# A change to a kernel

A Trainium2 kernel in raw Bass. Each change is traced through the code before it is run; then its result is given, and at the end why.

## The inputs

The reference program's inputs, by name, type and shape:

~~~text
x: float32 [1250, 512]
src: int32 [41250]
dst: int32 [41250]
L0_gnn_W1_rel: float32 [512, 512]
L0_gnn_b1: float32 [512]
L0_gnn_W1_root: float32 [512, 512]
L0_gnn_W2_rel: float32 [512, 512]
L0_gnn_b2: float32 [512]
L0_gnn_W2_root: float32 [512, 512]
L0_ffn_Wr: float32 [512, 8]
L0_ffn_W1: float32 [8, 512, 256]
L0_ffn_b1: float32 [8, 256]
L0_ffn_W2: float32 [8, 256, 512]
L0_ffn_b2: float32 [8, 512]
~~~

## The kernel

This version passes the check below. Parts that the changes do not touch are left out, as marked.

~~~python
import concourse.bass as bass
from concourse import mybir
from contextlib import ExitStack
import itertools
F32, I32, BF16 = mybir.dt.float32, mybir.dt.int32, mybir.dt.bfloat16
ALU, ACT, AX = mybir.AluOpType, mybir.ActivationFunctionType, mybir.AxisListType
P = 128
N, E, D = 1250, 41250, 512
C = D // P
NX, F = 8, 256
FC = F // P
CAP = 512
NQ = -(-N // P)
NS = NQ * P
LIGHT = N - (NQ - 1) * P
SHADOW = P - LIGHT
DROWS = 125
DLEN = E // DROWS
SLOTS = 12
MAXR = 64
FLYING = 3
LW = MAXR + 8
RUN = LW
ZERO = N
TROWS = N + 1 + P
BIG = 3.4028235e38
TOP = 3.3895313892515355e38
EPS = 1e-5
PAIR = 2
SUBS = SLOTS // PAIR
LAP = 2 * SUBS
SPANS = ((0, LIGHT), (P, NS))
SHIFTS = (28, 24, 20, 16, 12, 8, 4, 0)
NEWTON = 3
RSQRT = 4 + 2 * NEWTON
J = P // NX
NC = 10
CN = N // NC
KP = 2
TC = NC * KP
PAIRS = TC // 2
LCAP = 40
LPAD = LCAP + 16
FIXED = 5
MINP = 2 * (FIXED + 1)
NEG = -3e38
PARTS = ((0, 112), (112, CN))
HPARTS = ((0, 1), (1, 2), (2, 4), (4, 6), (6, 8), (8, NC))
HGROUP = [i for i, (lo, hi) in enumerate(HPARTS) for _ in range(lo, hi)]
HEAVY = 3
GROUPS = ((0, 4), (4, 8), (8, NQ))
FIRST = 2
DOWN = 5
class Chain:
    def __init__(self, eng, sem):
        self.eng, self.sem, self.n = eng, sem, 0
    def do(self, ins):
        ins.then_inc(self.sem, 1)
        self.n += 1
        return self.n
    def link(self, ins):
        n = self.do(ins)
        self.eng.wait_ge(self.sem, n)
        return n
def build(nc, x, src, dst, w1_rel, b1, w1_root, w2_rel, b2, w2_root, wr, fw1, fb1, fw2, fb2, out):
    with ExitStack() as ctx:
        def sb(name, shape, dt=F32):
            return ctx.enter_context(nc.sbuf_tensor(name, shape, dt))
        def ps(name, shape, dt=F32):
            return ctx.enter_context(nc.psum_tensor(name, shape, dt))
        def sem(name):
            return ctx.enter_context(nc.semaphore(name))
        def dram(name, shape, dt=F32):
            return nc.dram_tensor(name, shape, dt, kind="Internal").ap()
# ... lines 75 to 80 left out
        ttd = dram("ttd", (NQ, TC * P), BF16)
# ... lines 82 to 87 left out
        idx1 = weights[:, 4 * C * D + NC * 3 * D // 2:4 * C * D + NX * C * F].bitcast(I32)
# ... lines 89 to 107 left out
        ident, ones = sb("ident", [P, P]), sb("ones", [P, P])
        nident, npcol = sb("nident", [P, P], BF16), sb("npcol", [P, 1])
        LT = sb("LT", [P, NS])
        rest_of = LT[:, 0:NQ * LW].rearrange("p (q k) -> p q k", q=NQ)
        left = LT[:, NQ * LW:NQ * (LW + LPAD)].rearrange("p (q k) -> p q k", q=NQ)
        ldiff = weights[:, 8 * C * D:8 * C * D + NQ * LPAD].rearrange("p (q k) -> p q k", q=NQ)
        slots = [sb(f"slots{u}", [P, TC * P // 2]) for u in range(2)]
        sel = [m[:, :].bitcast(BF16).rearrange("p (k m) -> p k m", k=TC) for m in slots]
# ... lines 116 to 137 left out
        stage = weights[:, 12 * C * D - (NC + 2) * D:12 * C * D - 2 * D].rearrange("p (c d) -> p c d", c=NC)
# ... lines 139 to 184 left out
        meta1 = sb("meta1", [1, 2 * NQ + 1], I32)
        both1 = sb("both1", [1, NQ], I32)
        evens, nvalid, base = sb("evens", [NQ, 2], I32), sb("nvalid", [P, NQ]), sb("base", [P, NC])
        fbk, fb2_ = sb("fbk", [P, NQ]), sb("fb2_", [P, NQ])
# ... lines 189 to 191 left out
        over, good, goodi = sb("over", [NQ, 2]), sb("good", [P, 1]), sb("goodi", [1, 1], I32)
# ... lines 193 to 214 left out
        wtok = sb("wtok", [P, NQ, NX])
        prow = ps("prow", [P, 3 * 512])
        pt0, pt1, pg = (prow[:, 512 * i:512 * i + 512] for i in range(3))
        pp = [ps("pp0", [P, 2, 512]), ps("pp1", [P, 2, 512])]
        ph, po = ([pp[i][:, u, :] for u in range(2)] for i in range(2))
        pl = ps("pl", [P, 512])
        names = """x dst small dnx gt gfree gedge gmax edge general w fw fw2 tab src dstf rec recs xs
            ready done fin rT rTe aT aTe gn h sc xin x2 xn nT nTe lg lge xns bn rc ra b2s hc hh hr hm hl nmx exp
            apart_s warm apart_g apart_v out add neg bits bias pairs pa merge mask
            li gr xt xte hb ge ob oe du dg dd dy xo bp wy""".split()
        S = {n: sem("s_" + n) for n in names}
        s_gather = [[sem(f"s_gather{l}_{j}") for j in range(LAP)] for l in range(2)]
        s_ic = [[sem(f"s_ic{l}_{b}") for b in range(2)] for l in range(2)]
        s_sel, s_hot = ([sem(f"{n}{u}") for u in range(2)] for n in ("s_sel", "s_hot"))
        s_rows = [sem(f"s_rows{q}") for q in range(NQ)]
        s_run = [sem(f"s_run{q}") for q in range(NQ)]
        s_hx = [sem(f"s_hx{i}") for i in range(len(HPARTS))]
        s_w1 = [sem(f"s_w1_{e}") for e in range(NX)]
        s_rowsin = [sem(f"s_rowsin{i}") for i in range(3)]
        v, a, t, g, s = nc.vector, nc.scalar, nc.tensor, nc.gpsimd, nc.sync
        cv, ca, ct, cg = (Chain(e, sem(n)) for e, n in ((v, "c_vec"), (a, "c_act"), (t, "c_pe"), (g, "c_pool")))
        def after(eng, chain, n):
            eng.wait_ge(chain.sem, n)
# ... lines 238 to 257 left out
        def select(m, op, base, pat, mult, fill):
            return cg.do(g.affine_select(out=m, in_=m, compare_op=op, fill=fill, base=base, pattern=pat,
                                         channel_multiplier=mult))
# ... lines 261 to 290 left out
        zeros = zrow.bitcast(BF16).unsqueeze(1)
        a.dma_start(hot[CN:CN + 1, :, 0, :], negrow.unsqueeze(1).to_broadcast([1, NC, D])).then_inc(S["neg"], 16)
        a.dma_start(hot[CN:CN + 1, :, 1:3, :].rearrange("p c w d -> p c (w d)"), zeros.to_broadcast([1, NC, 2 * D]))\
            .then_inc(S["neg"], 16)
        for r in range(CN + 1, P):
            a.dma_start(hot[r:r + 1, :, :, :].rearrange("p c w d -> p (c w d)").rearrange("p (i d) -> p i d", d=2 * D),
                        zeros.to_broadcast([1, 3 * NC // 2, 2 * D])).then_inc(S["neg"], 16)
        after(a, cg, n_ident)
        n_nident = ca.do(a.activation(nident[:, :], ident[:, :], ACT.Copy, scale=-1.0))
# ... lines 300 to 309 left out
        HQ = NQ // 2
        xc = x.rearrange("(c p) d -> p c d", p=CN)
        for lo, hi in PARTS:
            s.dma_start(big_x[lo:hi, 0:HQ, :], xc[lo:hi, 0:HQ, :]).then_inc(S["x"], 16)
        s.wait_ge(s_rows[NQ - 1], 16)
        for lo, hi in PARTS:
            s.dma_start(big_x[lo:hi, HQ:NQ, :], xc[lo:hi, HQ:NQ, :]).then_inc(S["x"], 16)
        for i, w in enumerate((w1_rel, w1_root, w2_rel, w2_root)):
            s.dma_start(wraw[:, i, :, :], w.rearrange("(c p) i -> p c i", p=P)).then_inc(S["w"], 16)
# ... lines 319 to 360 left out
        def spread(col, diagf):
            return v.tensor_tensor(diagf.rearrange("p (q k) -> p q k", q=NQ),
                                   ident[:, :].unsqueeze(1).to_broadcast([P, NQ, P]),
                                   col.unsqueeze(2).to_broadcast([P, NQ, P]), ALU.mult)
        def row_on_all(col, diagf):
            after(t, cv, cv.do(spread(col, diagf)))
            return [ct.do(t.matmul(prow[:, i:i + 512], ones[:, :], diagf[:, i:i + 512], start=True, stop=True))
                    if i + 512 <= NS else
                    ct.do(t.matmul(prow[:, i:NS], ones[:, :], diagf[:, i:NS], start=True, stop=True))
                    for i in range(0, NS, 512)]
# ... lines 371 to 412 left out
        for i, first in enumerate((2, 1, 0)):
            s.dma_start(recs[:, 1 + 3 * i:4 + 3 * i, :], ranked[:, first:NQ - 1:3, :]).then_inc(S["recs"], 16)
        s.dma_start(k0i[:, :], recd[N - SHADOW - 1:N - SHADOW, 2:3].to_broadcast([P, 1])).then_inc(S["recs"], 16)
        after(a, cg, n_neg)
        after(a, cv, n_mean)
# ... lines 418 to 423 left out
        for lo, hi in PARTS:
# ... lines 425 to 449 left out
        n_low = {}
        def middle(c):
            b = (pt0, pt1, pg)[c % 3]
            if c >= 3:
                after(t, ca, n_low[c - 3])
            after(t, ca, n_high[c])
            ct.do(t.matmul(b[0:CN, :], ident[0:CN, 0:CN], big_x[0:CN, c, :], start=True, stop=False))
            after(a, ct, ct.do(t.matmul(b[0:CN, :], nident[0:CN, 0:CN], hot[0:CN, c, 0, :], start=False, stop=True)))
            n_mid[c] = ca.do(a.activation(hot[0:CN, c, 1, :], b[0:CN, :], ACT.Copy))
        def low(c):
            b = (pt0, pt1, pg)[c % 3]
            after(t, ca, n_mid[c])
            ct.do(t.matmul(b[0:CN, :], ident[0:CN, 0:CN], big_x[0:CN, c, :], start=True, stop=False))
            ct.do(t.matmul(b[0:CN, :], nident[0:CN, 0:CN], hot[0:CN, c, 0, :], start=False, stop=False))
            after(a, ct, ct.do(t.matmul(b[0:CN, :], nident[0:CN, 0:CN], hot[0:CN, c, 1, :], start=False, stop=True)))
            n_low[c] = ca.do(a.activation(hot[0:CN, c, 2, :], b[0:CN, :], ACT.Copy))
# ... lines 466 to 488 left out
        for q in range(NQ):
            g.indirect_dma_start(runs[:, q, :], None, srcp,
                                 bass.IndirectOffsetOnAxis(starti[:, q:q + 1], 1)).then_inc(s_run[q], 16)
        def input_rows(qs):
            for q in qs:
                g.indirect_dma_start(xs[q], None, x, bass.IndirectOffsetOnAxis(nodei[:, q:q + 1], 0)).then_inc(S["xin"], 16)
        def first_rows(qs):
            for q in qs:
                g.indirect_dma_start(own_row[q], None, tab1,
                                     bass.IndirectOffsetOnAxis(nodei[:, q:q + 1], 0)).then_inc(S["xs"], 16)
        cv.do(v.memset(half3[:, :], 1.5))
        cv.link(v.tensor_scalar(k0s[:, :], shm[:, :], 2.0, -1.0, ALU.mult, ALU.add))
        cv.link(v.tensor_scalar(cap[:, :], k0s[:, :], BIG, None, ALU.mult))
        after(v, cg, n_iota)
        cv.do(v.tensor_copy(pcol[:, :], jji[:, :]))
        n_npcol = cv.do(v.tensor_scalar(npcol[:, :], jji[:, :], -1.0, None, ALU.mult))
        cv.do(v.tensor_scalar(pos[:, :], sdeg[:, :], 0.0, None, ALU.is_gt))
        n_nodei = cv.do(v.tensor_copy(nodei[:, :], node[:, :]))
        after(g, cv, n_nodei)
        input_rows(range(HQ, NQ))
        g.wait_ge(S["tab"], n_tab)
        first_rows(range(HQ, NQ))
        cv.link(v.tensor_tensor(within[:, :, :], kio.unsqueeze(1).to_broadcast([P, NQ, RUN]),
                                scnt[:, :].unsqueeze(2).to_broadcast([P, NQ, RUN]), ALU.is_lt))
        cv.link(v.tensor_copy(nodef[:, :], node[:, :]))
        cv.link(v.tensor_scalar(k0s[:, :], pcol[:, :], float(ZERO + 1), None, ALU.add))
        cv.link(v.tensor_tensor(k0s[:, :], k0s[:, :], nodef[:, 0:1], ALU.subtract))
        cv.link(v.tensor_scalar(k0s[:, :], k0s[:, :], shm[:, :], None, ALU.mult))
        cv.link(v.tensor_tensor(nodef[:, 0:1], nodef[:, 0:1], k0s[:, :], ALU.add))
        n_nodeo = cv.do(v.tensor_copy(nodeo[:, :], nodef[:, :]))
        cv.do(v.memset(left[:, :, :], 0.0))
        for lo, hi in ((0, HQ), (HQ, NQ)):
# ... lines 521 to 575 left out
        def sorted_left(qs):
            n = {q: n_taken for q in qs}
            for it in range(LCAP // 8):
                for q in qs:
                    after(v, cv, n[q])
                    n[q] = cv.do(v.max(out=left[:, q, 8 * it:8 * it + 8], in_=rest_of[:, q, 0:MAXR]))
                if it + 1 < LCAP // 8:
                    for q in qs:
                        after(v, cv, n[q])
                        n[q] = cv.do(v.match_replace(out=rest_of[:, q, :], in_to_replace=left[:, q, 8 * it:8 * it + 8],
                                                     in_values=rest_of[:, q, :], imm_value=0.0))
        def differences(lo, hi):
            after(v, cv, cv.n)
            cv.link(v.tensor_tensor(ldiff[:, lo:hi, :], left[:, lo:hi, :],
                                    fbk[:, lo:hi].unsqueeze(2).to_broadcast([P, hi - lo, LPAD]), ALU.subtract))
            return cv.do(v.scalar_tensor_tensor(ldiff[:, lo:hi, :], left[:, lo:hi, :], 0.0, ldiff[:, lo:hi, :],
                                                ALU.is_gt, ALU.mult))
# ... lines 593 to 606 left out
                                     tloc[:, h * NQ // 2:(h + 1) * NQ // 2, :].rearrange("p q k -> p (q k)"), ident[:, :]))
        low(NC - 1)
        after(a, ct, n_tt)
        n_bits = ca.do(a.activation(tbits[0:NQ * TC // 2, :, :], po[1][0:NQ * TC // 2, 0:2 * P].rearrange("p (h m) -> p h m", h=2),
                                    ACT.Copy))
        after(a, ca, n_bits)
        for h in range(2):
            a.dma_start(ttd.rearrange("(h q) (k m) -> h (q k) m", h=2, m=P)[h, :, :], tbits[0:NQ * TC // 2, h, :])\
                .then_inc(S["bits"], 16)
        after(g, ca, n_low[NC - 1])
        first_rows(range(0, HQ))
        def selectors(q):
            a.dma_start(sel[q % 2].rearrange("p k m -> p (k m)"), ttd[q:q + 1, :].to_broadcast([P, TC * P]))\
                .then_inc(s_sel[q % 2], 16)
        def one_hot(q, u):
            a.wait_ge(s_sel[u], q // 2 * 16 + 16)
            a.activation(sel[u], sel[u], ACT.Abs, bias=npcol[:, :]).then_inc(s_hot[u], 1)
            a.wait_ge(s_hot[u], q // 2 * 2 + 1)
            a.activation(sel[u], sel[u], ACT.Relu, bias=ones[:, 0:1], scale=-1.0).then_inc(s_hot[u], 1)
        a.wait_ge(S["bits"], 32)
        selectors(0)
        cv.link(v.scalar_tensor_tensor(fb2_[:, :], fbk[:, :], float(-ZERO), pos[:, :], ALU.add, ALU.mult))
        cv.link(v.scalar_tensor_tensor(fb2_[:, :], fb2_[:, :], float(ZERO), node[:, :], ALU.add, ALU.subtract))
        cv.link(v.scalar_tensor_tensor(fb2_[:, :], fb2_[:, :], good[:, :], node[:, :], ALU.mult, ALU.add))
        cv.link(v.tensor_scalar(fbk[:, :], fb2_[:, :], 1.0, None, ALU.add))
        after(v, ct, n_starts)
        cv.do(v.tensor_scalar(meta1[:, 0:NQ + 1], pl[0:1, 32:32 + NQ + 1], 0.5, None, ALU.mult))
        n_meta1 = cv.do(v.tensor_scalar(meta1[:, NQ + 1:], pl[0:1, 33 + NQ:33 + 2 * NQ], 0.5, -float(FIXED - 3),
                                        ALU.mult, ALU.add))
        after(v, ct, n_wraw)
        n_lists_first = differences(0, FIRST)
        after(v, cv, n_meta1)
        n_meta = cv.link(v.scalar_tensor_tensor(both1[:, :], meta1[:, 0:NQ], 64.0, meta1[:, NQ + 1:], ALU.mult, ALU.add))
        sorted_left(range(FIRST, NQ))
        n_lists = differences(FIRST, NQ)
        after(a, cv, n_meta1)
        starts1 = [a.value_load(meta1[0:1, q:q + 1], min_val=0, max_val=(NQ - 1) * LCAP // 2) * 2 for q in range(NQ)]
        after(a, cv, n_npcol)
        n_idx1s = {}
        for q in range(NQ):
            if q == 0:
                after(a, cv, n_lists_first)
            if q == FIRST:
                selectors(1)
                one_hot(0, 0)
                after(a, cv, n_lists)
            n_idx1 = n_idx1s[q] = ca.do(a.activation(idx1[:, bass.ds(starts1[q], LPAD)], ldiff[:, q, :], ACT.Identity,
                                        bias=fb2_[:, q:q + 1], scale=good[:, :]))
            after(a, ca, n_idx1)
        one_hot(1, 1)
        after(g, ct, ct.n)
        v.wait_ge(S["tab"], n_tab)
        v.wait_ge(S["src"], 32)
        after(t, cv, n_meta)
        after(t, ca, n_low[NC - 1])
        t.wait_ge(S["neg"], 64)
        t.wait_ge(S["bias"], 48)
        v.sem_inc(S["done"], SUBS)
        g.sem_inc(S["ready"], FLYING)
        tables = (tab1, tab2[0:N + 1, :])
        tabc = tab2[0:N, :].rearrange("(c p) d -> p c d", p=CN)
        for l in range(2):
# ... lines 669 to 673 left out
            def load_indices(i, b):
                s.dma_start(ic[:, b * SLOTS:(b + 1) * SLOTS], idx1[:, bass.ds((i * 2 + b) * SLOTS, SLOTS)])\
                    .then_inc(s_ic[l][b], 16)
# ... lines 677 to 702 left out
            if l:
                for i, (c0, c1) in enumerate(HPARTS):
                    for lo, hi in PARTS:
                        s.dma_start(stage[lo:hi, c0:c1, :], tabc[lo:hi, c0:c1, :]).then_inc(s_hx[i], 16)
            def landed(n, j):
                s.wait_ge(s_gather[l][j], n)
                s.sem_inc(S["ready"], 1)
# ... lines 710 to 717 left out
            n = s.snap(n_pairs_s // LAP * 32 + 32)
            for j in range(LAP - 1):
                with s.If(n_pairs_s % LAP > j):
                    landed(n, j)
            with s.Fori(0, 1):
                s.sem_inc(S["apart_s"], 1)
            g.wait_ge(S["general"], l + 1)
            if l == 0:
                after(g, ca, n_idx1s[FIRST - 1])
                n_pairs = g.value_load(meta1[0:1, NQ:NQ + 1], min_val=NQ * MINP // 2, max_val=NQ * LCAP // 2)
            base_g = n_pairs if l else 0
            def gathers(i, j):
                b, h = j // SUBS, j % SUBS
                g.wait_ge(S["done"], base_g + i * LAP + (j + 1))
                g.sem_inc(S["apart_g"], 1)
                g.wait_ge(S["ready"], base_g + i * LAP + (j + 1))
                g.sem_inc(S["apart_g"], 1)
                if h == 0:
                    g.wait_ge(s_ic[l][b], i * 16 + 16)
                    g.sem_inc(S["apart_g"], 1)
                for k in range(PAIR):
                    g.indirect_dma_start(ring[:, h * PAIR + k, :], None, tables[l],
                                         bass.IndirectOffsetOnAxis(ic[:, j * PAIR + k:j * PAIR + k + 1], 0))\
                        .then_inc(s_gather[l][j], 16)
# ... lines 742 to 745 left out
                with g.If(n_pairs % LAP > j):
                    gathers(n_pairs // LAP, j)
            with g.Fori(0, 1):
                g.sem_inc(S["apart_g"], 1)
            if l == 0:
                for q in range(NQ):
                    g.wait_ge(S["hc"], q + 1)
                    g.indirect_dma_start(tab2, bass.IndirectOffsetOnAxis(nodeo[:, q:q + 1], 0), stage[:, q, :], None)\
                        .then_inc(S["sc"], 16)
                    if q == NQ - 2:
                        input_rows(range(0, HQ))
            good_v = v.value_load(goodi[0:1, 0:1], min_val=0, max_val=1)
            with v.If(good_v == 0):
                if l == 0:
                    v.wait_ge(S["bits"], 32)
                    after(v, ca, n_idx1)
                v.wait_ge(S["gt"], 32 * l + 16)
                v.memset(maxima, -BIG).then_inc(S["gmax"], 1)
                v.wait_ge(S["gmax"], 3 * l + 1)
# ... lines 765 to 782 left out
            def pe_pair(k, j):
                v.wait_ge(S["pairs"], k * PAIRS + (j + 1))
                v.wait_ge(S["pa"], k * PAIRS + j)
                v.tensor_tensor(acc[:, :, :], acc[:, :, :], pp[j % 2][:, :, :], ALU.max).then_inc(S["pa"], 1)
            def in_ring(slot):
                return ring.rearrange("p (h a) d -> p h a d", a=2)[:, bass.ds(slot % SUBS, 1), :, :]\
                    .rearrange("p h a d -> p (h a) d")
            def pool_pair(slot):
                v.wait_ge(S["ready"], first_pair + slot + (FLYING + 1))
                v.wait_ge(S["done"], first_pair + slot + SUBS)
                v.tensor_tensor(accg, accg, in_ring(slot), ALU.max).then_inc(S["done"], 1)
            def first_three(k, lo):
                v.wait_ge(S["ready"], first_pair + lo + (FLYING + 1))
                v.wait_ge(S["pairs"], k * PAIRS + 1)
                v.tensor_tensor(acc[:, :, :], in_ring(lo), pp[0][:, :, :], ALU.max).then_inc(S["pa"], 1)
                v.wait_ge(S["pa"], k * PAIRS + 1)
                v.sem_inc(S["apart_v"], 1)
                if k % NQ == HEAVY:
                    v.wait_ge(S["ready"], first_pair + lo + (FLYING + 2))
                    v.wait_ge(S["done"], first_pair + lo + SUBS)
                    v.scalar_tensor_tensor(accg, carry[:, :].unsqueeze(1).to_broadcast([P, 2, D]), cap[:, :],
                                           in_ring(lo + 1), ALU.min, ALU.max).then_inc(S["done"], 2)
                    pool_pair(lo + 2)
                else:
                    v.wait_ge(S["ready"], first_pair + lo + (FLYING + 3))
                    v.wait_ge(S["done"], first_pair + lo + SUBS)
                    v.tensor_tensor(accg, in_ring(lo + 1), in_ring(lo + 2), ALU.max).then_inc(S["done"], 3)
            def clamp(q):
                v.wait_ge(S["h"], q + 1)
                v.tensor_scalar(stage[:, q, :], own_row[q], TOP, None, ALU.min).then_inc(S["hc"], 1)
            def rest(c):
                v.wait_ge(S["hh"], c + 1)
                v.tensor_tensor(stage[0:CN, c, :], stage[0:CN, c, :], hot[0:CN, c, 0, :], ALU.subtract).then_inc(S["hr"], 1)
            def lowest(c):
                v.wait_ge(S["hm"], c + 1)
                v.tensor_tensor(hot[0:CN, c, 2, :], stage[0:CN, c, :], hot[0:CN, c, 1, :], ALU.subtract).then_inc(S["hl"], 1)
            def add_and_moments(q):
                v.wait_ge(S["gn"], NQ + q + 1)
                v.scalar_tensor_tensor(xs[q], pg, 0.0, xs[q], ALU.max, ALU.add).then_inc(S["x2"], 1)
                v.wait_ge(S["x2"], q + 1)
                v.bn_stats(st2[:, :], xs[q]).then_inc(S["bn"], 1)
                v.wait_ge(S["bn"], 2 * q + 1)
                v.sem_inc(S["apart_v"], 1)
                if q:
                    v.wait_ge(S["xn"], q)
                v.bn_aggr(mv2[:, :], st2[:, :]).then_inc(S["bn"], 1)
            def guess(q):
                v.wait_ge(S["bn"], 2 * q + 2)
                v.sem_inc(S["apart_v"], 1)
                for i, ins in enumerate(itertools.islice(rsqrt_steps(rs2, mv2[:, 1:2], rva, rvb), 4)):
                    ins.then_inc(S["rc"], 1)
                    v.wait_ge(S["rc"], 4 * q + i + 1)
            def normalize(q):
                v.wait_ge(S["bn"], 2 * q + 2)
                v.sem_inc(S["apart_v"], 1)
                done = 0
                for ins in rsqrt_steps(rs2, mv2[:, 1:2], rva, rvb):
                    ins.then_inc(S["rc"], 1)
                    done += 1
                    v.wait_ge(S["rc"], 4 * q + done)
                v.wait_ge(S["nT"], q)
                v.wait_ge(S["xns"], 16 * q)
                v.tensor_scalar(xin[:, :], xs[q], mv2[:, 0:1], rs2[:, 0:1], ALU.subtract, ALU.mult)\
                    .then_inc(S["xn"], 1)
            def merge(k):
# ... lines 848 to 850 left out
                if l:
                    v.scalar_tensor_tensor(acc[:, :, :], accg, BIG, acc[:, :, :], ALU.min, ALU.max).then_inc(S["merge"], 1)
                else:
                    v.tensor_tensor(acc[:, :, :], acc[:, :, :], accg, ALU.max).then_inc(S["merge"], 1)
                v.wait_ge(S["merge"], NQ + 2 * q + 1 if l else q + 1)
                if k:
                    v.wait_ge(S["aT"], k)
                if l == 0:
                    v.tensor_tensor(agg[:, :], acc[:, 0, :], acc[:, 1, :], ALU.max).then_inc(S["fin"], 1)
                    if q == 0:
                        v.wait_ge(S["fin"], 1)
                        cv.link(v.tensor_copy(carry[:, :], agg[:, :]))
                else:
                    v.tensor_tensor(acc[:, 0, :], acc[:, 0, :], acc[:, 1, :], ALU.max).then_inc(S["merge"], 1)
                    v.wait_ge(S["merge"], NQ + 2 * q + 2)
                    v.scalar_tensor_tensor(agg[:, :], acc[:, 0, :], TOP, acc[:, 0, :], ALU.is_lt, ALU.mult)\
# ... lines 867 to 869 left out
            def vec_tile(k):
                q = k % NQ
                both = v.value_load(both1[0:1, q:q + 1], min_val=MINP // 2 - 2, max_val=NQ * LCAP // 2 * 64)
                lo, m = both // 64, both % 64
                if k:
                    v.wait_ge(S["fin"], k)
                    v.sem_inc(S["apart_v"], 1)
                if k == NQ:
                    rest(0)
                    rest(1)
                    lowest(0)
                    rest(2)
                    lowest(1)
                    rest(3)
                    lowest(2)
                    first_three(k, lo)
                    for j in range(1, PAIRS):
                        if j + 3 < NC:
                            rest(j + 3)
                        if j + 2 < NC:
                            lowest(j + 2)
                        pe_pair(k, j)
                        if j == 6:
                            with v.Fori(3, m) as i:
                                pool_pair(lo + i)
                        if j == 7:
                            pool_pair(lo + m)
                        if j == 8:
                            pool_pair(lo + m + 1)
                else:
                    first_three(k, lo)
                    pe_pair(k, 1)
                    pe_pair(k, 2)
                    if l:
                        add_and_moments(q - 1)
                        pe_pair(k, 3)
                        guess(q - 1)
                    else:
                        pe_pair(k, 3)
                    pe_pair(k, 4)
                    if l == 0 and q:
                        clamp(q - 1)
                    pe_pair(k, 5)
                    with v.Fori(3, m) as i:
                        pool_pair(lo + i)
                    pe_pair(k, 6)
                    pe_pair(k, 7)
                    pool_pair(lo + m)
                    pe_pair(k, 8)
                    pool_pair(lo + m + 1)
                    pe_pair(k, 9)
                v.wait_ge(S["done"], first_pair + lo + m + (SUBS + 2))
                v.sem_inc(S["apart_v"], 1)
                merge(k)
            if l:
                v.wait_ge(S["fin"], NQ)
                v.wait_ge(S["gn"], NQ)
                cv.link(v.tensor_scalar(key[:, :], node[:, :], -1.0 / 4096, 2047.0 / 4096, ALU.mult, ALU.add))
                n_diag = cv.do(spread(key[:, :], iddiag))
                cv.do(v.tensor_copy(vals[:, :, :, 0], pcol[:, :].unsqueeze(1).to_broadcast([P, NQ, NX])))
                cv.do(v.tensor_copy(vals[:, :, :, 1], qcol[:, :].unsqueeze(2).to_broadcast([P, NQ, NX])))
                cv.do(v.tensor_scalar(nhi, nodei[:, :], 5, None, ALU.logical_shift_right))
                cv.link(v.tensor_scalar(nlo, nodei[:, :], 31, None, ALU.bitwise_and))
                cv.do(v.tensor_copy(vals[:, :, :, 2], nhi.unsqueeze(2).to_broadcast([P, NQ, NX])))
                cv.do(v.tensor_copy(vals[:, :, :, 3], nlo.unsqueeze(2).to_broadcast([P, NQ, NX])))
                v.wait_ge(S["xin"], 16 * NQ)
            for q in range(NQ):
                vec_tile(l * NQ + q)
            if l == 0:
                clamp(NQ - 1)
            else:
                cv.link(v.tensor_scalar(j15[:, :], jji[:, :], J - 1, None, ALU.bitwise_and))
                cv.do(v.tensor_copy(jf[:, :], j15[:, :]))
                for k, sh in enumerate(SHIFTS):
                    if k:
                        cv.do(v.tensor_scalar(jsh[:, k:k + 1], j15[:, :], sh, None, ALU.logical_shift_left))
                    else:
                        cv.do(v.tensor_scalar(jsh[:, 0:1], j15[:, :], 7, sh, ALU.bitwise_and, ALU.logical_shift_left))
                cv.link(v.tensor_scalar(ti[:, :], jji[:, :], 4, 1, ALU.logical_shift_right, ALU.bitwise_and))
# ... lines 949 to 955 left out
                normalize(NQ - 1)
            def four(dst_bank, in_, event):
                for c in range(C):
                    ins = t.transpose(dst_bank[:, c * P:c * P + P], in_[:, c * P:c * P + P], ident[:, :])
                ins.then_inc(S[event], 1)
            def root(k):
                if k == 0:
                    t.wait_ge(S["xs"], 16 * NQ)
                if k:
                    t.wait_ge(S["rTe"], k)
                if k >= NQ:
                    t.wait_ge(S["h"], k - NQ + 1)
                four(pt0, own_row[k % NQ], "rT")
            def root_product(k, cs):
                if cs[0] == 0:
                    t.wait_ge(S["rTe"], k + 1)
                    if k:
                        t.wait_ge(S["h"] if k <= NQ else S["x2"], k if k <= NQ else k - NQ)
                    t.matmul(pg, ones3[:, :], bias3[:, l, :], start=True, stop=False)
                for c in cs:
                    t.matmul(pg, rootT[:, c, :], wroot[l][:, c, :], start=False, stop=False)
            def neighbours(k):
                t.wait_ge(S["fin"], k + 1)
                four(pt1, agg, "aT")
            def neighbours_product(k, cs=range(C)):
                if cs[0] == 0:
                    t.wait_ge(S["aTe"], k + 1)
                for c in cs:
                    ins = t.matmul(pg, aggT[:, c, :], wrel[l][:, c, :], start=False, stop=c == C - 1)
                if cs[-1] == C - 1:
                    ins.then_inc(S["gn"], 1)
            def turn_rows(q):
                t.wait_ge(S["xn"], q + 1)
                four(pt0, xin, "nT")
            def logits(q):
                t.wait_ge(S["nTe"], q + 1)
                for c in range(C):
                    ins = t.matmul(pl[:, 0:P], wrx[:, c, :, :].rearrange("p e j -> p (e j)"), own_row[q][:, c * P:c * P + P],
                                   start=c == 0, stop=c == C - 1)
                ins.then_inc(S["lg"], 1)
            def pairs(k, js):
                u = k % 2
                for j in js:
                    if j == 0:
                        t.wait_ge(s_hot[u], k // 2 * 2 + 2)
                    if j > 1 or k:
                        t.wait_ge(S["pa"], k * PAIRS + (j - 1))
                    if k == NQ:
                        t.wait_ge(S["hl"], j + 1)
                    for i in range(KP):
                        for w in range(3):
                            ins = t.matmul(pp[j % 2][:, i, :], sel[u][:, j * KP + i, :], hot[:, j, w, :],
                                           start=w == 0, stop=w == 2)
                    ins.then_inc(S["pairs"], 1)
# ... lines 1010 to 1036 left out
            def next_selectors(k):
                a.wait_ge(S["pairs"], k * PAIRS + PAIRS)
                a.dma_start(sel[k % 2].rearrange("p k m -> p (k m)"),
                            ttd[(k + 2) % NQ:(k + 2) % NQ + 1, :].to_broadcast([P, TC * P])).then_inc(s_sel[k % 2], 16)
            def own_rows(k):
                a.wait_ge(S["rT"], k + 1)
                a.activation(rootT[:, :, :].rearrange("p c m -> p (c m)"), pt0, ACT.Copy).then_inc(S["rTe"], 1)
            def aggregate(k):
                a.wait_ge(S["aT"], k + 1)
                a.activation(aggT[:, :, :].rearrange("p c m -> p (c m)"), pt1, ACT.Copy).then_inc(S["aTe"], 1)
            def hidden_rows(q):
                a.wait_ge(S["gn"], q + 1)
                a.activation(own_row[q], pg, ACT.Relu).then_inc(S["h"], 1)
            def middles():
                def high(c):
                    a.wait_ge(s_hx[HGROUP[c]], 32)
                    a.activation(hot[0:CN, c, 0, :], stage[0:CN, c, :], ACT.Copy).then_inc(S["hh"], 1)
                def middle_part(c):
                    a.wait_ge(S["hr"], c + 1)
                    a.activation(hot[0:CN, c, 1, :], stage[0:CN, c, :], ACT.Copy).then_inc(S["hm"], 1)
                high(0)
                high(1)
                for c in range(NC):
                    middle_part(c)
                    if c + 2 < NC:
                        high(c + 2)
            def refine(q):
                a.wait_ge(S["rc"], 4 * q + 4)
                n = 3 * NEWTON * q + 2 * q
                for i in range(NEWTON):
                    a.activation(rvb[:, :], rs2[:, :], ACT.Square).then_inc(S["ra"], 1)
                    a.wait_ge(S["ra"], n + 3 * i + 1)
                    a.activation(rvb[:, :], rvb[:, :], ACT.Identity, bias=half3[:, :], scale=rva[:, :]).then_inc(S["ra"], 1)
                    a.wait_ge(S["ra"], n + 3 * i + 2)
                    a.activation(rs2[:, :], rs2[:, :], ACT.Copy, scale=rvb[:, :]).then_inc(S["ra"], 1)
                    a.wait_ge(S["ra"], n + 3 * i + 3)
                n += 3 * NEWTON
                a.activation(nm2[:, :], mv2[:, 0:1], ACT.Copy, scale=rs2[:, :]).then_inc(S["ra"], 1)
                a.wait_ge(S["ra"], n + 1)
                a.activation(nm2[:, :], nm2[:, :], ACT.Copy, scale=-1.0).then_inc(S["ra"], 1)
                a.wait_ge(S["ra"], n + 2)
                if q:
                    a.wait_ge(S["nT"], q)
                    a.wait_ge(S["xns"], 16 * q)
                a.activation(xin[:, :], xs[q], ACT.Identity, bias=nm2[:, :], scale=rs2[:, :]).then_inc(S["xn"], 1)
            def turned(q):
                a.wait_ge(S["xn"], q + 1)
                a.dma_start(xnd[q * P:q * P + P, :], xin[:, :]).then_inc(S["xns"], 16)
                a.wait_ge(S["nT"], q + 1)
                a.activation(own_row[q], pt0, ACT.Copy).then_inc(S["nTe"], 1)
                a.wait_ge(S["lg"], q + 1)
                a.activation(LT[:, q * P:q * P + P], pl[:, 0:P], ACT.Copy).then_inc(S["lge"], 1)
# ... lines 1089 to 1121 left out
        for i, (lo, hi) in enumerate(SPANS):
# ... lines 1123 to 1136 left out
        def dense_up(k):
            f, (lo, hi) = halves[k][0], GROUPS[halves[k][1]]
            bank = (ph[0], ph[1], po[0], po[1])[k % 4]
            if k >= 4:
                t.wait_ge(S["dg"], k - 3)
            for c in range(C):
                ins = t.matmul(bank[:, 0:(hi - lo) * P].rearrange("p (q m) -> p q m", m=P),
                               w1s[:, 0, c, f * P:f * P + P], turned_rows[:, lo:hi, c, :], start=c == 0, stop=c == C - 1)
            ins.then_inc(S["du"], 1)
        def dense_gelu(k):
            f, (lo, hi) = halves[k][0], GROUPS[halves[k][1]]
            bank = (ph[0], ph[1], po[0], po[1])[k % 4]
            a.wait_ge(S["du"], k + 1)
            a.activation(slots[f][:, lo * P:hi * P], bank[:, 0:(hi - lo) * P], ACT.Gelu, bias=b1c[:, f:f + 1])\
                .then_inc(S["dg"], 1)
        def dense_down(q):
            bank = (po[0], po[1], ph[0], ph[1])[q % 4]
            if q == 0:
                t.wait_ge(S["dg"], len(halves))
                t.wait_ge(S["fw"], 16)
            if q >= 4:
                t.wait_ge(S["dy"], q - 3)
            for f in range(FC):
                ins = t.matmul(bank, slots[f][:, q * P:q * P + P], w2s[:, 0, f, :], start=f == 0, stop=f == FC - 1)
            ins.then_inc(S["dd"], 1)
        def dense_rows(q):
            bank = (po[0], po[1], ph[0], ph[1])[q % 4]
            a.wait_ge(S["dd"], q + 1)
            a.activation(dense_y[:, q, :], bank, ACT.Copy).then_inc(S["dy"], 1)
# ... lines 1166 to 1189 left out
        cg.do(g.iota(lanes, pattern=[[1, P]], base=0, channel_multiplier=0))
        after(g, cg, cg.do(g.iota(quarter, pattern=[[1, 4]], base=0, channel_multiplier=0)))
        n_tri = cg.do(g.tensor_copy(tri_b, tri_f))
        def out_rows(q):
            m = P if q else LIGHT
            g.wait_ge(S["xo"], q + 1)
            g.indirect_dma_start(out, bass.IndirectOffsetOnAxis(nodei[0:m, q:q + 1], 0), xs[q][0:m, :], None)\
                .then_inc(S["out"], 16)
# ... lines 1198 to 1204 left out
        def digits(row, thr, op):
            cv.link(v.tensor_scalar(row_t, row, thr, None, op, ALU.add, accum_out=cn[:, :]))
            cv.link(v.transpose(t32[:, :], cn[:, :].to_broadcast([P, 32])))
            cv.link(v.scalar_tensor_tensor(c32[:, :], t32[:, :], float(CAP), same[:, :], op, ALU.mult,
                                           accum_out=dgt[:, :]))
        cv.link(v.tensor_tensor(th[:, :], Tv[:, :], jsh[:, 0:1], ALU.bitwise_or))
        for k, sh in enumerate(SHIFTS):
# ... lines 1212 to 1235 left out
        def columns(bank, row, of):
            for q in range(NQ):
                n = ct.do(t.matmul(bank[:, q * NX:q * NX + NX], row[:, q * P:q * P + P], of, start=True, stop=True))
            return n
        def tokens(bank):
            return bank[:, 0:NQ * NX].rearrange("p (q e) -> p q e", e=NX)
# ... lines 1242 to 1278 left out
        def weight_rows():
            after(v, ct, n_prefix)
            return cv.do(v.scalar_tensor_tensor(LT[:, :], LT[:, :], rse[:, :], row_m, ALU.mult, ALU.mult))
        def bias_rows(q):
            if q == 0:
                t.wait_ge(S["b2s"], 16)
                after(t, cv, n_wrow)
                t.wait_ge(S["dy"], NQ)
            if q >= 2:
                t.wait_ge(S["xo"], q - 1)
            t.matmul(pp[1][:, q % 2, :], LT[:, q * P:q * P + P], b2_of, start=True, stop=True).then_inc(S["bp"], 1)
        def weigh_dense(q):
            v.wait_ge(S["dy"], q + 1)
            v.scalar_tensor_tensor(xs[q], dense_y[:, q, :], wtok[:, q, 0:1], xs[q], ALU.mult, ALU.add).then_inc(S["wy"], 1)
            v.wait_ge(S["wy"], q + 1)
            v.wait_ge(S["bp"], q + 1)
            v.tensor_tensor(xs[q], xs[q], pp[1][:, q % 2, :], ALU.add).then_inc(S["xo"], 1)
        n_listed, n_list, n_read, n_lists_of = {}, {}, {}, {}
        sums = [m[:, P:P + 28] for m in (pg, pl)]
        def build_list(i):
            e = i + 1
            cv.do(v.tensor_tensor(listed[i % 2], vals[:, :, e, :].unsqueeze(3).to_broadcast([P, NQ, 7, 4]),
                                  inblock[:, :, e, :].unsqueeze(2).to_broadcast([P, NQ, 7, 4]), ALU.mult))
            n_listed[i] = cv.do(v.tensor_tensor(oned[i % 2], lane[:, :, e:e + 1].to_broadcast([P, NQ, P]),
                                                lanes.unsqueeze(1).to_broadcast([P, NQ, P]), ALU.is_equal))
        def sum_list(i):
            after(t, cv, n_listed[i])
            if i >= 2:
                after(t, cv, n_read[i - 2])
            for q in range(NQ):
                n_list[i] = ct.do(t.matmul(sums[i % 2], oned[i % 2][:, q, :],
                                           listed[i % 2][:, q, :, :].rearrange("p v b -> p (v b)"),
                                           start=q == 0, stop=q == NQ - 1))
        def read_list(i):
            e, m = i + 1, fetched[:, i % 2, :]
            after(v, ct, n_list[i])
            n_read[i] = cv.link(v.tensor_copy(m, sums[i % 2]))
            cv.do(v.scalar_tensor_tensor(slot_of[:, e, :], m[:, 4:8], float(P), m[:, 0:4], ALU.mult, ALU.add))
            cv.do(v.scalar_tensor_tensor(node_of[:, e, :], m[:, 8:12], 32.0, m[:, 12:16], ALU.mult, ALU.add))
            cv.link(v.tensor_tensor(weight_of[:, e, :], m[:, 16:20], m[:, 20:24], ALU.add))
            n_lists_of[i] = cv.do(v.tensor_tensor(weight_of[:, e, :], weight_of[:, e, :], m[:, 24:28], ALU.add))
        def evacuate_rows(i):
            for b in range(4):
                v.wait_ge(S["xt"], 4 * i + b + 1)
                v.tensor_copy(rowsT[i % 2][:, :, b * P:b * P + P], (pt0, pt1)[b % 2].rearrange("p (c m) -> p c m", c=C))\
                    .then_inc(S["xte"], 1)
        def turn(i):
            t.wait_ge(s_rowsin[i % 3], 64 * (i // 3) + 64)
            for b in range(4):
                if 4 * i + b >= 2:
                    t.wait_ge(S["xte"], 4 * i + b - 1)
                four((pt0, pt1)[b % 2], rows_e[i % 3][b], "xt")
        def up(i):
            t.wait_ge(s_w1[i + 1], 16)
            t.wait_ge(S["xte"], 4 * i + 4)
            if i:
                t.wait_ge(S["ge"], 2 * i)
            for f in range(FC):
                for c in range(C):
                    ins = t.matmul(pp[0][:, f, :], w1s[:, i + 1, c, f * P:f * P + P], rowsT[i % 2][:, c, :],
                                   start=c == 0, stop=c == C - 1)
                ins.then_inc(S["hb"], 1)
        def down(i):
            t.wait_ge(S["ge"], 2 * i + 2)
            for b in range(4):
                if 4 * i + b >= 2:
                    t.wait_ge(S["oe"], 4 * i + b - 1)
                elif i == 0:
                    t.wait_ge(S["xo"], NQ - 1 + b)
                for f in range(FC):
                    ins = t.matmul(pp[1][:, b % 2, :], hidden[i % 2][:, f, b * P:b * P + P], w2s[:, i + 1, f, :],
                                   start=f == 0, stop=f == FC - 1)
                ins.then_inc(S["ob"], 1)
        def gelus(i):
            for f in range(FC):
                a.wait_ge(S["hb"], 2 * i + f + 1)
                a.activation(hidden[i % 2][:, f, :], pp[0][:, f, :], ACT.Gelu, bias=b1c[:, (i + 1) * FC + f:(i + 1) * FC + f + 1])\
                    .then_inc(S["ge"], 1)
        def weigh(i):
            for b in range(4):
                if b == 0 and i >= 2:
                    a.wait_ge(S["add"], 64 * (i - 1))
                a.wait_ge(S["ob"], 4 * i + b + 1)
                a.activation(own_row[i % 2 * 4 + b], pp[1][:, b % 2, :], ACT.Copy, scale=weight_of[:, i + 1, b:b + 1])\
                    .then_inc(S["oe"], 1)
        def fetch(i):
            after(g, cv, n_lists_of[i])
            if i >= 3:
                g.wait_ge(S["xt"], 4 * (i - 2))
            else:
                g.wait_ge(S["xns"], 16 * NQ)
            for b in range(4):
                g.indirect_dma_start(rows_e[i % 3][b], None, xnd, bass.IndirectOffsetOnAxis(slot_of[:, i + 1, b:b + 1], 0))\
                    .then_inc(s_rowsin[i % 3], 16)
        def add_rows(i):
            if i:
                g.wait_ge(S["add"], 64 * i)
            else:
                g.wait_ge(S["out"], 16 * NQ)
            for b in range(4):
                g.wait_ge(S["oe"], 4 * i + b + 1)
                g.indirect_dma_start(out, bass.IndirectOffsetOnAxis(node_of[:, i + 1, b:b + 1], 0), own_row[i % 2 * 4 + b],
                                     None, compute_op=ALU.add).then_inc(S["add"], 16)
# ... lines 1382 to 1415 left out
NAMES = ["x", "src", "dst", "L0_gnn_W1_rel", "L0_gnn_b1", "L0_gnn_W1_root", "L0_gnn_W2_rel", "L0_gnn_b2",
         "L0_gnn_W2_root", "L0_ffn_Wr", "L0_ffn_W1", "L0_ffn_b1", "L0_ffn_W2", "L0_ffn_b2"]
def kernel(**inputs):
# ... lines 1419 to 1423 left out
    for name in NAMES:
        a = np.ascontiguousarray(inputs[name])
        arrays[f"in_{name}"] = a
        args.append(nc.dram_tensor(f"in_{name}", a.shape, mybir.dt.from_np(a.dtype), kind="ExternalInput").ap())
    out = nc.dram_tensor("out_0", (N, D), F32, kind="ExternalOutput").ap()
# ... lines 1429 to 1431 left out
~~~

## The check

Each version is built for the chip and then run in the instruction-level simulator with its race detector on. The run must end, and the outputs must be finite and agree with the reference within bounds. A version can fail by a data race, a semaphore race, a deadlock, NaN or inf, wrong values, a read of memory that it has not written, or a refusal by the build. The simulator fills memory that was never written with NaN and refuses most reads of bytes that still belong to an earlier tile.

## Change 1, to the kernel above

~~~diff
--- before.py
+++ after.py
@@ -50,6 +50,7 @@
 HEAVY = 3
 GROUPS = ((0, 4), (4, 8), (8, NQ))
 FIRST = 2
+EARLY, LATE = range(0, NC // 2), range(NC // 2, NC)
 DOWN = 5
 class Chain:
     def __init__(self, eng, sem):
@@ -221,7 +222,7 @@
         names = """x dst small dnx gt gfree gedge gmax edge general w fw fw2 tab src dstf rec recs xs
             ready done fin rT rTe aT aTe gn h sc xin x2 xn nT nTe lg lge xns bn rc ra b2s hc hh hr hm hl nmx exp
             apart_s warm apart_g apart_v out add neg bits bias pairs pa merge mask
-            li gr xt xte hb ge ob oe du dg dd dy xo bp wy""".split()
+            li gr xt xte hb ge ob oe du dg dd dy xo bp wy sh oh""".split()
         S = {n: sem("s_" + n) for n in names}
         s_gather = [[sem(f"s_gather{l}_{j}") for j in range(LAP)] for l in range(2)]
         s_ic = [[sem(f"s_ic{l}_{b}") for b in range(2)] for l in range(2)]
@@ -505,7 +506,6 @@
         cv.do(v.tensor_scalar(pos[:, :], sdeg[:, :], 0.0, None, ALU.is_gt))
         n_nodei = cv.do(v.tensor_copy(nodei[:, :], node[:, :]))
         after(g, cv, n_nodei)
-        input_rows(range(HQ, NQ))
         g.wait_ge(S["tab"], n_tab)
         first_rows(range(HQ, NQ))
         cv.link(v.tensor_tensor(within[:, :, :], kio.unsqueeze(1).to_broadcast([P, NQ, RUN]),
@@ -613,8 +613,6 @@
         for h in range(2):
             a.dma_start(ttd.rearrange("(h q) (k m) -> h (q k) m", h=2, m=P)[h, :, :], tbits[0:NQ * TC // 2, h, :])\
                 .then_inc(S["bits"], 16)
-        after(g, ca, n_low[NC - 1])
-        first_rows(range(0, HQ))
         def selectors(q):
             a.dma_start(sel[q % 2].rearrange("p k m -> p (k m)"), ttd[q:q + 1, :].to_broadcast([P, TC * P]))\
                 .then_inc(s_sel[q % 2], 16)
@@ -623,8 +621,18 @@
             a.activation(sel[u], sel[u], ACT.Abs, bias=npcol[:, :]).then_inc(s_hot[u], 1)
             a.wait_ge(s_hot[u], q // 2 * 2 + 1)
             a.activation(sel[u], sel[u], ACT.Relu, bias=ones[:, 0:1], scale=-1.0).then_inc(s_hot[u], 1)
-        a.wait_ge(S["bits"], 32)
-        selectors(0)
+        def selected(chunks):
+            lo, hi = chunks[0] * KP, (chunks[-1] + 1) * KP
+            return sel[0][:, lo:hi, :], ttd[0:1, lo * P:hi * P].to_broadcast([P, (hi - lo) * P])
+        def selectors_of_first(chunks, event):
+            columns, packed = selected(chunks)
+            a.dma_start(columns.rearrange("p k m -> p (k m)"), packed).then_inc(event, 16)
+        def one_hot_of_first(chunks, event, made):
+            columns, _ = selected(chunks)
+            a.wait_ge(event, 16)
+            a.activation(columns, columns, ACT.Abs, bias=npcol[:, :]).then_inc(made, 1)
+            a.wait_ge(made, 1)
+            a.activation(columns, columns, ACT.Relu, bias=ones[:, 0:1], scale=-1.0).then_inc(made, 1)
         cv.link(v.scalar_tensor_tensor(fb2_[:, :], fbk[:, :], float(-ZERO), pos[:, :], ALU.add, ALU.mult))
         cv.link(v.scalar_tensor_tensor(fb2_[:, :], fb2_[:, :], float(ZERO), node[:, :], ALU.add, ALU.subtract))
         cv.link(v.scalar_tensor_tensor(fb2_[:, :], fb2_[:, :], good[:, :], node[:, :], ALU.mult, ALU.add))
@@ -639,20 +647,35 @@
         n_meta = cv.link(v.scalar_tensor_tensor(both1[:, :], meta1[:, 0:NQ], 64.0, meta1[:, NQ + 1:], ALU.mult, ALU.add))
         sorted_left(range(FIRST, NQ))
         n_lists = differences(FIRST, NQ)
+        after(g, cv, n_meta1)
+        n_pairs = g.value_load(meta1[0:1, NQ:NQ + 1], min_val=NQ * MINP // 2, max_val=NQ * LCAP // 2)
+        after(g, ca, n_low[NC - 1])
+        first_rows(range(0, HQ))
+        n_idx1s = {}
+        def index_columns(q, at):
+            n_idx1s[q] = ca.do(a.activation(idx1[:, at], ldiff[:, q, :], ACT.Identity, bias=fb2_[:, q:q + 1],
+                                            scale=good[:, :]))
+            after(a, ca, n_idx1s[q])
+        def start_of(q):
+            return a.value_load(meta1[0:1, q:q + 1], min_val=0, max_val=(NQ - 1) * LCAP // 2) * 2
         after(a, cv, n_meta1)
-        starts1 = [a.value_load(meta1[0:1, q:q + 1], min_val=0, max_val=(NQ - 1) * LCAP // 2) * 2 for q in range(NQ)]
+        starts1 = {1: start_of(1)}
+        after(a, cv, n_lists_first)
+        index_columns(0, slice(0, LPAD))
+        index_columns(1, bass.ds(starts1[1], LPAD))
+        a.wait_ge(S["bits"], 32)
+        selectors_of_first(EARLY, S["sh"])
+        selectors_of_first(LATE, s_sel[0])
+        for q in range(FIRST, NQ):
+            starts1[q] = start_of(q)
         after(a, cv, n_npcol)
-        n_idx1s = {}
-        for q in range(NQ):
-            if q == 0:
-                after(a, cv, n_lists_first)
-            if q == FIRST:
-                selectors(1)
-                one_hot(0, 0)
-                after(a, cv, n_lists)
-            n_idx1 = n_idx1s[q] = ca.do(a.activation(idx1[:, bass.ds(starts1[q], LPAD)], ldiff[:, q, :], ACT.Identity,
-                                        bias=fb2_[:, q:q + 1], scale=good[:, :]))
-            after(a, ca, n_idx1)
+        one_hot_of_first(EARLY, S["sh"], S["oh"])
+        one_hot_of_first(LATE, s_sel[0], s_hot[0])
+        selectors(1)
+        after(a, cv, n_lists)
+        for q in range(FIRST, NQ):
+            index_columns(q, bass.ds(starts1[q], LPAD))
+        n_idx1 = n_idx1s[NQ - 1]
         one_hot(1, 1)
         after(g, ct, ct.n)
         v.wait_ge(S["tab"], n_tab)
@@ -724,7 +747,7 @@
             g.wait_ge(S["general"], l + 1)
             if l == 0:
                 after(g, ca, n_idx1s[FIRST - 1])
-                n_pairs = g.value_load(meta1[0:1, NQ:NQ + 1], min_val=NQ * MINP // 2, max_val=NQ * LCAP // 2)
+                g.wait_ge(S["bits"], 32)
             base_g = n_pairs if l else 0
             def gathers(i, j):
                 b, h = j // SUBS, j % SUBS
@@ -752,6 +775,8 @@
                     g.wait_ge(S["hc"], q + 1)
                     g.indirect_dma_start(tab2, bass.IndirectOffsetOnAxis(nodeo[:, q:q + 1], 0), stage[:, q, :], None)\
                         .then_inc(S["sc"], 16)
+                    if q == NQ - 3:
+                        input_rows(range(HQ, NQ))
                     if q == NQ - 2:
                         input_rows(range(0, HQ))
             good_v = v.value_load(goodi[0:1, 0:1], min_val=0, max_val=1)
@@ -797,6 +822,9 @@
                 v.tensor_tensor(acc[:, :, :], in_ring(lo), pp[0][:, :, :], ALU.max).then_inc(S["pa"], 1)
                 v.wait_ge(S["pa"], k * PAIRS + 1)
                 v.sem_inc(S["apart_v"], 1)
+                if k:
+                    second_and_third(k, lo)
+            def second_and_third(k, lo):
                 if k % NQ == HEAVY:
                     v.wait_ge(S["ready"], first_pair + lo + (FLYING + 2))
                     v.wait_ge(S["done"], first_pair + lo + SUBS)
@@ -810,6 +838,9 @@
             def clamp(q):
                 v.wait_ge(S["h"], q + 1)
                 v.tensor_scalar(stage[:, q, :], own_row[q], TOP, None, ALU.min).then_inc(S["hc"], 1)
+            def clamp_last(q):
+                v.wait_ge(S["gn"], q + 1)
+                v.tensor_scalar(stage[:, q, :], pg, 0.0, TOP, ALU.max, ALU.min).then_inc(S["hc"], 1)
             def rest(c):
                 v.wait_ge(S["hh"], c + 1)
                 v.tensor_tensor(stage[0:CN, c, :], stage[0:CN, c, :], hot[0:CN, c, 0, :], ALU.subtract).then_inc(S["hr"], 1)
@@ -900,6 +931,8 @@
                     first_three(k, lo)
                     pe_pair(k, 1)
                     pe_pair(k, 2)
+                    if k == 0:
+                        second_and_third(k, lo)
                     if l:
                         add_and_moments(q - 1)
                         pe_pair(k, 3)
@@ -936,7 +969,7 @@
             for q in range(NQ):
                 vec_tile(l * NQ + q)
             if l == 0:
-                clamp(NQ - 1)
+                clamp_last(NQ - 1)
             else:
                 cv.link(v.tensor_scalar(j15[:, :], jji[:, :], J - 1, None, ALU.bitwise_and))
                 cv.do(v.tensor_copy(jf[:, :], j15[:, :]))
@@ -971,6 +1004,8 @@
                     t.wait_ge(S["rTe"], k + 1)
                     if k:
                         t.wait_ge(S["h"] if k <= NQ else S["x2"], k if k <= NQ else k - NQ)
+                    if k == NQ:
+                        t.wait_ge(S["hc"], NQ)
                     t.matmul(pg, ones3[:, :], bias3[:, l, :], start=True, stop=False)
                 for c in cs:
                     t.matmul(pg, rootT[:, c, :], wroot[l][:, c, :], start=False, stop=False)
@@ -996,7 +1031,9 @@
             def pairs(k, js):
                 u = k % 2
                 for j in js:
-                    if j == 0:
+                    if k == 0 and j == EARLY[0]:
+                        t.wait_ge(S["oh"], 2)
+                    if j == (LATE[0] if k == 0 else 0):
                         t.wait_ge(s_hot[u], k // 2 * 2 + 2)
                     if j > 1 or k:
                         t.wait_ge(S["pa"], k * PAIRS + (j - 1))
~~~

### Trace

1. Hunks in order.
 - Constants: `EARLY` = range(0, 5) and `LATE` = range(5, 10). `NC` is defined above them.
 - Names: semaphores `sh` and `oh` are added.
 - Pool: `input_rows(range(HQ, NQ))` leaves its early place. `first_rows(range(0, HQ))` moves below a new early `value_load` of `n_pairs`.
 - ACT: tile 0's selector load into `slots[0]` and its one-hot are split in halves. Index columns 0 and 1 go first, the rest last.
 - Layer 0 on Pool: the `value_load` becomes a wait on `bits`.
 - Pool: `input_rows(HQ..NQ)` now follows scatter q = 7.
 - Vector: `second_and_third` is split out and runs after pair 2 for k = 0.
 - Vector: `clamp_last` reads `pg`; PE waits for `hc` before reusing `pg` at k = NQ.
 - PE: `pairs` waits for `oh` at j = 0 and `s_hot[0]` at j = 5 when k = 0.

2. Semaphores. `names` held 76 entries and now holds 78. Lists: gathers 24, ic 4, sel and hot 4, rows 10, run 10, hx 6, w1 8, rowsin 3, making 69. Chains add 4, so the printed total is 151. The Trainium skill gives 256 per NeuronCore; this total leaves room.

3. Selector halves. `lo, hi` is 0, 10 for EARLY and 10, 20 for LATE. The destination is `sel[0][:, lo:hi, :]`, 1280 bf16 per partition, contiguous. The source is `ttd[0:1, lo * P:hi * P]`, columns 0..1279 and 1280..2559 of a row of TC * P = 2560. Both come after `a.wait_ge(S["bits"], 32)`, which covers the two stores of `ttd`. The halves use different semaphores, so 16 on each means its own full transfer, which answers the skill's warning about two flights on one semaphore.

4. One-hot counts. The EARLY half waits `sh` 16, Abs raises `oh` to 1, the wait for 1 precedes Relu, and Relu makes 2. The LATE half does the same with `s_sel[0]` 16 and `s_hot[0]` 1, 2. Does a later trip disagree? Tile 2 loads through `next_selectors(0)`, taking `s_sel[0]` to 32; `one_hot(2, 0)` waits 2 // 2 * 16 + 16 = 32 and `s_hot[0]` 3. At k = 10, PE waits 10 // 2 * 2 + 2 = 12, six uses of two increments. The counts are unchanged.

5. PE reads of tile 0. Pair j reads `sel[0]` rows 2j and 2j + 1. Pairs 0..4 touch rows 0..9, behind `oh` 2. Pairs 5..9 touch rows 10..19, behind `s_hot[0]` 2. ACT may still be working on rows 10..19 while PE reads rows 0..9; those bytes are disjoint. Overwriting for tile 2 waits for `pairs` 10, so both halves are consumed.

6. Index columns. Tile 0 now uses `slice(0, LPAD)` in place of a loaded start. Is start 0 truly zero? `lo` for tile 0 comes from `meta1[0]` too. The column `NQ` is the total, and the entry for tile 0 is bounded by `min_val=0`, so entry 0 looks like an exclusive prefix. The producer of `pl[0:1, 32:...]` is left out; the shape of NQ + 1 starts ending in a total supports zero. Each write of 56 columns may cover the next tile's head, so order matters: 0, 1, then 2..9, each followed by `after(a, ca, ...)`. That order holds. The greatest end is 360 + 56 = 416, inside the 512 columns of `idx1` (15872 to 16384 of `weights`).

7. Inputs of those writes. `ldiff[:, 0:2]` is behind `n_lists_first`; `fb2_` and `good` precede it in the Vector chain. `starts1[1]` is read after `n_meta1`. For q = 2..9 the starts load before the one-hots and the writes come after `n_lists`. `n_idx1 = n_idx1s[NQ - 1]` is the same last event Vector used before.

8. Pool order. `after(g, cv, n_meta1)` now stands in front of `first_rows(range(0, HQ))`. Could Vector need those rows before `n_meta1`? None of its printed waits up to there is for those rows; they are counted by `xs`, which PE waits for in `root(0)`. No cycle appears. `first_rows` keeps its wait for `n_low[NC - 1]`, which protects bytes read by the split of x. `n_pairs` is read after its writer and remains a register value.

9. The gather guard. Formerly `n_idx1s[1]` was issued on ACT after the wait for `bits`, so Pool inherited it. Now index 1 is earlier than `bits`. The new `g.wait_ge(S["bits"], 32)` restores that order before any gather writes `ring`. Sync's waits before `load_indices` are left out; its visible read is of `idx1`, written for tiles 0 and 1 under the same event names. Since a tile has at least MINP = 12 columns, tile 2 starts at column 24 or later.

10. Moved `input_rows(HQ..NQ)`. At q = 7 Pool issues five gathers, and at q = 8 five more; `xin` still reaches 160. Vector reads `xs` after `v.wait_ge(S["xin"], 16 * NQ)`. `nodei` was awaited by `after(g, cv, n_nodei)`, which stays. Does the later write hit another tenant of `xs[5..9]`? The allocation is left out; no printed layer-0 line reads those rows under that name.

11. Vector at k = 0. `first_three(0, lo)` does the first maximum into `acc`, raising `pa` to 1. Pairs 1 and 2 take `pa` to 3. Then `second_and_third` waits `ready` and `done` 6 and makes `accg`, raising `done` by 3. The first `pool_pair` follows pair 5 and reads `accg` after its `done` wait. PE needs only `pa`, so it proceeds. Pool has six pairs of initial credit, and pairs 0..2 are in flight without this release. For k = 1..19, `if k:` calls it in the old place, including k = 10; k = 3 and 13 keep HEAVY.

12. `clamp_last(9)` waits `gn` 10 and computes min(max(pg, 0), TOP), equal to the old clamp of the Relu result. `hc` becomes 10. PE's next write of `pg`, `root_product(10, ...)`, waits `h` 10 and now `hc` 10. Vector reaches the clamp with nothing from layer 1, so no deadlock. Write after read is closed.

13. `hidden_rows(9)` also waits `gn` 10 and reads `pg` on ScalarE, with nothing between it and Vector's read. The bytes are only read, so no values can be torn by a write. The PSUM page, however, warns that two engines reading one bank × quadrant at once collide on the chip. Whether the simulator reports two reads is not settled by the code; an ordinary race detector needs a write. This is the open risk.

14. Lost order through `h`: Vector formerly knew `h` 10 after the clamp. In layer 1 the printed Vector writes go to `key`, `iddiag`, `vals`, and `xs`, none being `own_row[9]` by name. PE still waits for `h` itself. Closed for the printed lines.

15. Weighing. Counts, halves and buffer reuse all close. The riskiest new access is Vector's read of `pg` in `clamp_last`; its reuse is closed by `t.wait_ge(S["hc"], NQ)`, while its overlap with ScalarE's read is a possible bank conflict if read pairs are counted. The forecast is a pass, with a data race by bank conflict as the chief alternative.

Verdict before the run: it passes the check (chance of passing: 74 in 100).

### Result

The version failed with a data race.

~~~text
PsumBankConflict: PSUM bank conflict (core 0): Activation READ(prow) and the earlier DVE READ(prow) both use PSUM bank 2, partitions 0-31, and nothing orders them: the earlier instruction is DVE instruction #593 and engine Activation is only synchronized with DVE instructions through #592.
Prior Instruction I-3826 : DVE TensorScalarPtr wait:S[s_gn]>=10 out=[dt.float32@weights_set+23040:[[24576, 128], [1, 512]]] in=[dt.float32@prow_set+1024:[[1536, 128], [1, 512]], 0, 338953138925153550000000000000000000000] op0=AluOpType.max reverse0=False op1=AluOpType.min reverse1=False apply_transpose=False is_tensor_scalar_addr=False is_scalar_tensor_tensor=False is_tensor_tensor_scan=False negate_second_output=False  update:S[s_hc]++1
Current Instruction I-4878 : ACT Activation wait:S[s_gn]>=10 out=[dt.float32@mem_set+15872:[[16384, 128], [1, 512]]] in=[dt.float32@prow_set+1024:[[1536, 128], [1, 512]], 0, 1, 0] func=ActivationFunctionType.Relu  update:S[s_h]++1
~~~

## Trying a fix

Step 13 found this: DVE #593, waiting `s_gn` 10 and raising `s_hc`, is `clamp_last(9)`; ACT's Relu, raising `s_h`, is `hidden_rows(9)`. Both read `pg`, bank 2. ACT must wait for `hc` 10; making Vector wait for `h` would undo the early clamp.

~~~diff
--- before.py
+++ after.py
@@ -1083,4 +1083,6 @@
                 a.activation(aggT[:, :, :].rearrange("p c m -> p (c m)"), pt1, ACT.Copy).then_inc(S["aTe"], 1)
             def hidden_rows(q):
+                if q == NQ - 1:
+                    a.wait_ge(S["hc"], NQ)
                 a.wait_ge(S["gn"], q + 1)
                 a.activation(own_row[q], pg, ACT.Relu).then_inc(S["h"], 1)
~~~

`hc` reaches 10 only when `clamp_last` has finished reading, so the two reads of bank 2 are ordered. No cycle appears: `clamp_last` needs `gn` 10, which ScalarE already awaited here, and not `h` 10. The remaining risk is a second fault that this one hid, such as another tenant of `xs[5..9]` under the moved input rows, or a Vector write that relied on `h` 10. A pass is likelier. Chance of passing: 80 in 100.

The patched version passed the check.

The run confirms that the added wait orders ScalarE's read after Vector's and that the check finds no second fault behind it; the patched version was not run on a chip. The patch cures the fault. It gives up the overlap of the last Relu with the last clamp and keeps the early clamp. PE's `t.wait_ge(S["hc"], NQ)` is now redundant, since `h` 10 implies `hc` 10. That `hidden_rows` runs only in layer 0 rests on left-out calls.

## Why change 1 failed

The deciding rule is in the message and in the Trainium skill's PSUM page: two engines may not use one bank and quadrant at once, reads against reads included. In the earlier kernel `clamp(NQ - 1)` waited for `h` and read `own_row[q]`, so Vector did not touch the bank here.

A chip would be harmed when the reads overlap: the skill reports ScalarE-read with VectorE-read raising `PSUM_COLLISION`, with mostly wrong data returned. Overlap is likely here, as both wait for one event.

The trace in hindsight. Step 13 went wrong in its weighing. It found the exact pair, then said "an ordinary race detector needs a write" and left the matter open. The check's list does not say that a data race needs a write, and the PSUM page counts two reads as a collision. Two facts in the printed code sufficed: `clamp_last` and `hidden_rows` wait on the same `gn` value, and neither waits for the other's `h` or `hc`.

Its sentence "so no values can be torn by a write" also misleads, since the skill measured colliding readers getting wrong data without any write. Step 12's closure is true for PE's reuse of `pg` only. Step 15 therefore ranked an unordered pair as merely possible. Step 14's list of Vector's printed layer-1 writes is also incomplete: `rest`, `lowest`, `normalize` and `merge` write `stage`, `hot`, `xin`, `acc` and `agg` too. None of these is `own_row[9]` by name, so this did not cause the failure.

The recounts hold: 78 named semaphores and 151 in all, `idx1` end 416 of 512, and `done` and `ready` 6 at tile 0. Step 6's zero start remains an inference, supported by the patched version's pass. The trace named no second fault, and none appeared.

To carry over. When a change adds or moves an engine's access to PSUM, such as a read moved from an SBUF copy to the PSUM source, list every other engine's access to that bank and quadrant, reads included. Each such pair must be ordered by waits, directly or through a chain of them. A wait that guards only the next PE write does not order two readers released by one event.
